# Reordered GpSimd and ScalarE work at the hand-over from the last attention sequences to the first expert steps

A Trainium2 kernel in raw Bass, reviewed for correctness before it was run.

## The reference

~~~python
import numpy as np
import jax
import jax.numpy as jnp
def _softmax(x, axis=-1):
    return jax.nn.softmax(x, axis=axis)
def _gelu(x):
    return jax.nn.gelu(x, approximate=True)
def _silu(x):
    return jax.nn.silu(x)
def _sigmoid(x):
    return jax.nn.sigmoid(x)
def _layernorm(x, axis=-1, eps=1e-05):
    m = jnp.mean(x, axis=axis, keepdims=True)
    v = jnp.var(x, axis=axis, keepdims=True)
    return (x - m) / jnp.sqrt(v + eps)
def _scatter_add(tgt, idx, src, axis=0):
    return tgt.at[idx].add(src)
def _segment_sum(src, seg, n):
    return jax.ops.segment_sum(src, seg, n)
kernel_name = 'mk_seq_postln_d1_jaxref_r8_89a4b8'
def setup_inputs(seed: int=0):
    np.random.seed(seed)
    _w = jnp.asarray
    def _L0_attn_setup():
        import jax, jax.numpy as jnp
        import numpy as np
        NUM_HEADS = 16
        EMB = 128
        DH = 64
        B, S = (4, 256)
        key = jax.random.key(seed)
        ks = jax.random.split(key, 9)
        sc = lambda fan_in: 1.0 / np.sqrt(fan_in)
        Wq = jax.random.uniform(ks[0], (NUM_HEADS, EMB, DH), minval=-sc(EMB), maxval=sc(EMB))
        Wk = jax.random.uniform(ks[1], (NUM_HEADS, EMB, DH), minval=-sc(EMB), maxval=sc(EMB))
        Wv = jax.random.uniform(ks[2], (NUM_HEADS, EMB, DH), minval=-sc(EMB), maxval=sc(EMB))
        bq = jax.random.uniform(ks[3], (NUM_HEADS, DH), minval=-sc(EMB), maxval=sc(EMB))
        bk = jax.random.uniform(ks[4], (NUM_HEADS, DH), minval=-sc(EMB), maxval=sc(EMB))
        bv = jax.random.uniform(ks[5], (NUM_HEADS, DH), minval=-sc(EMB), maxval=sc(EMB))
        Wo = jax.random.uniform(ks[6], (NUM_HEADS * DH, EMB), minval=-sc(NUM_HEADS * DH), maxval=sc(NUM_HEADS * DH))
        bo = jax.random.uniform(ks[7], (EMB,), minval=-sc(NUM_HEADS * DH), maxval=sc(NUM_HEADS * DH))
        x = jax.random.normal(ks[8], (B, S, EMB), dtype=jnp.float32)
        return {'x': x, 'Wq': Wq, 'Wk': Wk, 'Wv': Wv, 'bq': bq, 'bk': bk, 'bv': bv, 'Wo': Wo, 'bo': bo}
    _L0_attn_in = _L0_attn_setup()
    def _L0_ffn_setup():
        import jax, jax.numpy as jnp
        import numpy as np
        E = 8
        K = 2
        D = 128
        H = 4 * D
        EPS = 1e-05
        TEMP = 1.5
        key = jax.random.key(seed)
        ks = jax.random.split(key, 6)
        B, T = (2, 256)
        x = jax.random.normal(ks[0], (B, T, D), dtype=jnp.float32)
        gamma = jnp.ones((D,), dtype=jnp.float32)
        beta = jnp.zeros((D,), dtype=jnp.float32)
        router_w = jax.random.normal(ks[1], (E, D), dtype=jnp.float32) * 0.02
        W1 = jax.random.normal(ks[2], (E, D, H), dtype=jnp.float32) * 0.02
        W2 = jax.random.normal(ks[3], (E, H, D), dtype=jnp.float32) * 0.02
        return {'x': x, 'gamma': gamma, 'beta': beta, 'router_w': router_w, 'W1': W1, 'W2': W2}
    _L0_ffn_in = _L0_ffn_setup()
    _d = {'L0_attn_x': _L0_attn_in['x'], 'L0_attn_Wq': _L0_attn_in['Wq'], 'L0_attn_Wk': _L0_attn_in['Wk'], 'L0_attn_Wv': _L0_attn_in['Wv'], 'L0_attn_bq': _L0_attn_in['bq'], 'L0_attn_bk': _L0_attn_in['bk'], 'L0_attn_bv': _L0_attn_in['bv'], 'L0_attn_Wo': _L0_attn_in['Wo'], 'L0_attn_bo': _L0_attn_in['bo'], 'L0_ffn_gamma': _L0_ffn_in['gamma'], 'L0_ffn_beta': _L0_ffn_in['beta'], 'L0_ffn_router_w': _L0_ffn_in['router_w'], 'L0_ffn_W1': _L0_ffn_in['W1'], 'L0_ffn_W2': _L0_ffn_in['W2']}
    _x0 = _d['L0_attn_x']
    _d['L0_attn_x'] = jax.random.normal(jax.random.fold_in(jax.random.key(seed), 1), (32, 256, 128), dtype=_x0.dtype)
    del _x0
    return _d
def reference(L0_attn_x, L0_attn_Wq, L0_attn_Wk, L0_attn_Wv, L0_attn_bq, L0_attn_bk, L0_attn_bv, L0_attn_Wo, L0_attn_bo, L0_ffn_gamma, L0_ffn_beta, L0_ffn_router_w, L0_ffn_W1, L0_ffn_W2):
    def _L0_attn_ref(x, Wq, Wk, Wv, bq, bk, bv, Wo, bo):
        import jax, jax.numpy as jnp
        import numpy as np
        NUM_HEADS = 16
        EMB = 128
        DH = 64
        B, S = (4, 256)
        seq_len = x.shape[1]
        q = jnp.einsum('bse,hed->bhsd', x, Wq) + bq[None, :, None, :]
        k = jnp.einsum('bse,hed->bhsd', x, Wk) + bk[None, :, None, :]
        v = jnp.einsum('bse,hed->bhsd', x, Wv) + bv[None, :, None, :]
        scores = jnp.einsum('bhsd,bhtd->bhst', q, k) / jnp.sqrt(jnp.float32(DH))
        causal = jnp.tril(jnp.ones((seq_len, seq_len), dtype=bool))
        scores = jnp.where(causal[None, None, :, :], scores, -jnp.inf)
        attn = jax.nn.softmax(scores, axis=-1)
        out = jnp.einsum('bhst,bhtd->bhsd', attn, v)
        out = out.transpose(0, 2, 1, 3).reshape(x.shape[0], seq_len, NUM_HEADS * DH)
        return out @ Wo + bo
    def _L0_ffn_ref(x, gamma, beta, router_w, W1, W2):
        import jax, jax.numpy as jnp
        import numpy as np
        E = 8
        K = 2
        D = 128
        H = 4 * D
        EPS = 1e-05
        TEMP = 1.5
        res = x
        mu = jnp.mean(x, axis=-1, keepdims=True)
        var = jnp.mean(jnp.square(x - mu), axis=-1, keepdims=True)
        xn = (x - mu) * jax.lax.rsqrt(var + EPS) * gamma + beta
        logits = jnp.einsum('btd,ed->bte', xn, router_w)
        probs = jax.nn.softmax(logits / TEMP, axis=-1)
        w, idx = jax.lax.top_k(probs, K)
        wdense = jnp.sum(jax.nn.one_hot(idx, E, dtype=w.dtype) * w[..., None], axis=-2)
        h = jax.nn.silu(jnp.einsum('btd,edf->betf', xn, W1))
        y = jnp.einsum('betf,efd->betd', h, W2)
        out = jnp.einsum('bte,betd->btd', wdense, y)
        return out + res
    x = L0_attn_x
    x = _layernorm(x + _L0_attn_ref(x, L0_attn_Wq, L0_attn_Wk, L0_attn_Wv, L0_attn_bq, L0_attn_bk, L0_attn_bv, L0_attn_Wo, L0_attn_bo), axis=-1)
    x = _layernorm(x + _L0_ffn_ref(x, L0_ffn_gamma, L0_ffn_beta, L0_ffn_router_w, L0_ffn_W1, L0_ffn_W2), axis=-1)
    return x
_drawn_inputs = setup_inputs
def setup_inputs(seed=0):
    import zlib
    import numpy as np
    out = dict(_drawn_inputs(seed))
    spreads = {'L0_ffn_gamma': (1.0, 0.6), 'L0_ffn_beta': (0.0, 0.8)}
    factors = {'L0_attn_Wq': 3.209,
     'L0_attn_Wk': 3.197,
     'L0_attn_bq': 8.0,
     'L0_attn_bk': 8.0,
     'L0_attn_bo': 2.97,
     'L0_ffn_router_w': 8.0,
     'L0_ffn_W1': 8.0,
     'L0_ffn_W2': 8.0}
    for name, (base, spread) in spreads.items():
        noise = np.random.default_rng([zlib.crc32(name.encode()), seed]).standard_normal(out[name].shape)
        drawn = base * np.exp(spread * noise) if base else spread * noise
        out[name] = jnp.asarray(drawn.astype(out[name].dtype))
    for name, factor in factors.items():
        out[name] = (out[name] * factor).astype(out[name].dtype)
    return out
~~~

## The kernel before

This version passed the check below.

Parts that the change does not touch are left out, as marked.

~~~python
from contextlib import ExitStack
import concourse.bass as bass
from concourse import mybir
F32 = mybir.dt.float32
F32R = mybir.dt.float32r
BF16 = mybir.dt.bfloat16
U32 = mybir.dt.uint32
I32 = mybir.dt.int32
ALU = mybir.AluOpType
ACT = mybir.ActivationFunctionType
AX = mybir.AxisListType
P = 128
EPS = 1e-5
ROUTER_TEMP = 1.5
MASKED = -1e30
PAIRS = 8
TOP = 2
BLOCKS = 2
ROWS = BLOCKS * P
WBUFS = 4
LATER = 71
SILU_FROM = 6
FBUFS = 6
FRAW = 4
EARLY = 11
FIRST_LOAD, LOAD_EVERY = 37, 3
ROUNDER = 8388608.0
YBUFS = 4
FIN = 4
NO_TOKEN = 1e6
def postln_block(nc, x, wq, wk, wv, bq, bk, bv, wo, bo, gamma, beta, router_wt, w1, w2, out):
    SEQS, S, D = x.shape
    TILES = S // P
    HD = wq.shape[1]
    HEADS = 2 * PAIRS
    DH = HD // HEADS
    E = router_wt.shape[1]
    HID = w1.shape[1] // E
    CH = HID // P
    assert (S, D, DH, E, CH, TILES) == (256, P, 64, PAIRS, 4, 2)
    QUADS = PAIRS // 2
    LAST = SEQS * QUADS
    SCALE = DH ** -0.5
    TOKENS = SEQS * S
    CAP = TOKENS + ROWS
    TAIL = ROWS + 3 * S
    LINE = D + 5
    TOK, SLOT, GATE, MORE, KEEP = D, D + 1, D + 2, D + 3, D + 4
    NJ = (TOP * TOKENS + E * (ROWS - 1)) // ROWS
    COUNTED = 12
    NJ1 = -(-(TOP * COUNTED * S - E * (ROWS - 1)) // ROWS)
    STEPS_PER_EXPERT = -(-TOKENS // ROWS)
    FINS = TOKENS // P // FIN
    STAGES = (SEQS - COUNTED) // 2 + 1
    ENTRIES = STAGES * E
    NJ2 = NJ - NJ1
    SEQS_PER_FIN = FIN * P // S
# ... lines 58 to 60 left out
    queue = nc.dram_tensor("queue", (E * CAP + ROWS, LINE), F32, kind="Internal").ap()
    y_tok = nc.dram_tensor("y_tok", (TOP * TOKENS, D), F32, kind="Internal").ap()
    with ExitStack() as ctx:
        def sb(name, shape, dt=F32):
            return ctx.enter_context(nc.sbuf_tensor(name, shape, dt))
        def psum(name, shape):
            return ctx.enter_context(nc.psum_tensor(name, shape, F32))
        def sem(name):
            return ctx.enter_context(nc.semaphore(name))
# ... lines 70 to 376 left out
        MID = range(1, SEQS)
        LATE = range(2, SEQS)
# ... lines 379 to 470 left out
        def _(pool):
# ... lines 472 to 503 left out
            pool.memset(empty[:, :, TOK], NO_TOKEN)
            pool.affine_select(out=ident[:], in_=ident[:], compare_op=ALU.not_equal, fill=1.0, base=0,
                               pattern=[[-1, P]], channel_multiplier=1).then_inc(pool_const, 1)
            pool.affine_select(out=mask[:, 1, :], in_=mask[:, 1, :], compare_op=ALU.is_ge, fill=MASKED, base=0,
                               pattern=[[-1, P]], channel_multiplier=1)
            pool.affine_select(out=before_bf[:], in_=ones_bf[:], compare_op=ALU.is_ge, fill=0.0, base=-1,
                               pattern=[[1, P]], channel_multiplier=-1)
            pool.affine_select(out=upto[:], in_=upto[:], compare_op=ALU.is_ge, fill=0.0, base=0,
                               pattern=[[1, E], [-1, E]], channel_multiplier=0)
            pool.wait_ge(pool_const, 6)
            pool.memset(two_seqs[:], 2.0 * S).then_inc(consts_ready, 1)
            LINKS = 8
            def norm(n):
                link = lambda k: (n - 1) * LINKS + k
                par = (n - 1) % 2
                mean, var = mv[:, :, 0], mv[:, :, 1]
                pool.wait_ge(mv_done, n)
                pool.tensor_scalar(ln_b[:], var, 1.0 + EPS, EPS * EPS, ALU.mult, ALU.add).then_inc(ln_link, 1)
                pool.tensor_tensor(ln_negmean[:], mean, neg_one[:, 0:TILES], ALU.mult).then_inc(ln_link, 1)
                pool.tensor_tensor(ln_a[:], var, eps_sb[:, 0:TILES], ALU.add).then_inc(ln_link, 1)
                pool.wait_ge(ln_link, link(3))
                pool.tensor_tensor(ln_r12[:], ln_b[:], neg_half[:, 0:TILES], ALU.pow).then_inc(ln_link, 1)
                if n >= 3:
                    pool.wait_ge(tokens_sent[par], (n - 1 - par) * (TILES * TOP * 8))
                pool.tensor_tensor(z[:, par, :, TOK], z[:, par, :, TOK], two_seqs[:], ALU.add)
                pool.wait_ge(ln_link, link(4))
                pool.tensor_tensor(ln_shift_z[:], ln_negmean[:], ln_r12[:], ALU.mult).then_inc(ln_link, 1)
                pool.wait_ge(ln_link, link(5))
                for i in range(TILES):
                    ins = pool.tensor_scalar(z[:, par, i, 0:D], res[:, i, :], ln_r12[:, i:i + 1],
                                             ln_shift_z[:, i:i + 1], ALU.mult, ALU.add)
                ins.then_inc(z_done, 1)
                pool.tensor_tensor(ln_r1[:], ln_a[:], neg_half[:, 0:TILES], ALU.pow).then_inc(ln_link, 1)
                pool.tensor_tensor(ln_br[:], ln_b[:], ln_r12[:], ALU.mult).then_inc(ln_link, 1)
                pool.wait_ge(ln_link, link(6))
                pool.tensor_tensor(ln_r1neg[:], ln_r1[:], neg_two[:], ALU.mult).then_inc(ln_link, 1)
                pool.wait_ge(ln_link, link(8))
                pool.tensor_tensor(z[:, par, :, KEEP], ln_br[:], ln_r1neg[:], ALU.mult).then_inc(keep_done, 1)
            def slots(n):
                pool.wait_ge(ranks_done, n - 1)
                for i in range(TILES):
                    ins = pool.tensor_tensor(slot_part[:, i], chosen[:, i],
                                             slot_if[:, i].unsqueeze(1).to_broadcast([P, TOP, E]), ALU.mult)
                ins.then_inc(slot_part_done, 1)
                pool.wait_ge(slot_part_done, n - 1)
                half = slot_part[:].rearrange("p i k (a e) -> p (i k) a e", a=2)
                pool.tensor_tensor(slot_four[:], half[:, :, 0], half[:, :, 1], ALU.add).then_inc(slot_link, 1)
                pool.wait_ge(slot_link, (n - 2) * 2 + 1)
                half = slot_four[:].rearrange("p k (a e) -> p k a e", a=2)
                pool.tensor_tensor(slot_two[:], half[:, :, 0], half[:, :, 1], ALU.add).then_inc(slot_link, 1)
                pool.wait_ge(slot_link, (n - 2) * 2 + 2)
                pool.tensor_tensor(slot_f[:].rearrange("p i k -> p (i k)"), slot_two[:, :, 0], slot_two[:, :, 1], ALU.add
                                   ).then_inc(slot_f_done, 1)
                pool.wait_ge(slot_f_done, n - 1)
                if n >= 4:
                    pool.wait_ge(tokens_sent[n % 2], (n - 2 - n % 2) * (TILES * TOP * 8))
                pool.tensor_copy(slot_now[:, n % 2, :], slot_f[:].rearrange("p i k -> p (i k)"))
                pool.wait_ge(z_done, n - 1)
                pool.tensor_copy(z[:, n % 2, :, SLOT], slot_f[:, :, 1])
                pool.wait_ge(gates_done, n - 1)
                pool.tensor_copy(z[:, n % 2, :, GATE], gates[:, :, 0])
                pool.tensor_tensor(z[:, n % 2, :, MORE], gates[:, :, 1], gates[:, :, 0], ALU.subtract
                                   ).then_inc(slots_done, 1)
            def send_tokens(n, i):
                par = n % 2
                if i == 0:
                    pool.wait_ge(slots_done, n - 1)
                    pool.wait_ge(keep_done, n - 1)
                    if n == SEQS - 1:
                        pool.wait_ge(tails_zeroed, 16 * E)
                for k in range(TOP):
                    col = i * TOP + k
                    pool.indirect_dma_start(
                        queue, bass.IndirectOffsetOnAxis(ap=slot_now[:, par, col:col + 1], axis=0),
                        z[:, par, i, :], None).then_inc(tokens_sent[par], 16)
            def rest_of_w1(e):
                pool.wait_ge(w1_hi_done, e + 1)
                pool.tensor_tensor(weights[:, W1_LO + e * HID:W1_LO + (e + 1) * HID], w1_raw[:, e], w1_part[:, e % 2],
                                   ALU.subtract).then_inc(w1_lo_done, 1)
            def residual_input(n):
                pool.wait_ge(bo_done, 1)
                if n >= 2:
                    pool.wait_ge(res_done, n - 1)
                pool.wait_ge(x_loaded[(n - 1) % 2], ((n - 1) // 2 + 1) * 16)
                for i in range(TILES):
                    ins = pool.tensor_tensor(xb[:, i, :], x_raw[:, (n - 1) % 2, i, :], bo_sb[:], ALU.add)
                ins.then_inc(xb_done, 1)
            def round_outputs(s):
                m, first = s // QUADS, s % QUADS * 2
                pool.wait_ge(ot_done, s + 1)
                if m >= 1:
                    pool.wait_ge(out_half_ready, 2 * m - (1 if first < 4 else 0))
                pool.tensor_copy(ot_hi[:, first:first + 2, :], ot_at(s)).then_inc(ot_hi_done, 1)
            def rest_of_outputs(s):
                first = s % QUADS * 2
                pool.wait_ge(ot_hi_done, s + 1)
                pool.tensor_tensor(ot_lo[:, first:first + 2, :], ot_at(s), ot_hi[:, first:first + 2, :].bitcast(F32),
                                   ALU.subtract).then_inc(ot_lo_done, 1)
            def split_projection():
                pool.wait_ge(wo_loaded, 16)
                pool.tensor_copy(wo_hi[:], wo_sb[:]).then_inc(wo_hi_done, 1)
                pool.wait_ge(wo_hi_done, 1)
                pool.tensor_tensor(wo_lo[:], wo_sb[:], wo_hi[:].bitcast(F32), ALU.subtract).then_inc(wo_lo_done, 1)
            def step(n, q, d):
                if q in (0, 2) and n in MID:
                    round_outputs(d - 4)
                    pool.wait_ge(scores_ready, d * 2 + 1)
                    rest_of_outputs(d - 4)
                    round_outputs(d - 3)
                    rest_of_outputs(d - 3)
                if q == 0 and n - 1 in LATE:
                    slots(n - 1)
                    send_tokens(n - 1, 0)
                if q == 1 and n in MID:
                    pool.wait_ge(scores_ready, d * 2 + 1)
                    residual_input(n)
                if q == 1 and n - 1 in LATE:
                    send_tokens(n - 1, 1)
                if q == 3 and 2 <= n <= E + 1:
                    pool.wait_ge(scores_ready, d * 2 + 1)
                    rest_of_w1(n - 2)
                if q == 3 and n in MID:
                    norm(n)
            pool.wait_ge(small_loaded, 16 * 5)
            split_projection()
            sequences(step)
            pool.wait_ge(probs_done, LAST * 2)
            for s in range(LAST - 4, LAST - 2):
                round_outputs(s)
                rest_of_outputs(s)
            slots(SEQS - 1)
            send_tokens(SEQS - 1, 0)
            for s in range(LAST - 2, LAST):
                round_outputs(s)
                rest_of_outputs(s)
            residual_input(SEQS)
            send_tokens(SEQS - 1, 1)
            norm(SEQS)
            slots(SEQS)
            for i in range(TILES):
                send_tokens(SEQS, i)
            def piece_power(f):
                par = f % 2
                pool.wait_ge(g_a_done, f + 1)
                if f >= 2:
                    pool.wait_ge(g_out_done, f - 1)
                pool.tensor_tensor(g_r[:, par], g_a[:, par], neg_half[:], ALU.pow).then_inc(g_r_done, 1)
            def rest_of_expert_weights(j):
                if j == NJ1:
                    pool.wait_ge(table_done, 1)
                pool.wait_ge(m_z_ready, (j - 1) * 2)
                col = pool.value_load(tab_w[0:1, j:j + 1], min_val=0, max_val=(E - 1) * HID)
                pool.tensor_copy(m_w1[:, j % 2, 1], weights[:, bass.ds(col + W1_LO, HID)].bitcast(F32)
                                 ).then_inc(m_w_lo_done, 1)
            for j in range(NJ):
                if LATER <= j + 2 < NJ:
                    rest_of_expert_weights(j + 2)
                if j == 9:
                    slots(SEQS + 1)
                    for i in range(TILES):
                        send_tokens(SEQS + 1, i)
                if j - 2 in load_at[:EARLY - 1]:
                    piece_power(load_at.index(j - 2))
                pool.wait_ge(m_dest_done, j + 1)
                pool.wait_ge(m_rows_done, j + 1)
                for i in range(BLOCKS):
                    pool.indirect_dma_start(
                        y_tok, bass.IndirectOffsetOnAxis(ap=m_dest[:, j % (2 * YBUFS), i:i + 1], axis=0),
                        m_y[:, j % YBUFS, i, :], None, bounds_check=TOP * TOKENS - 1, oob_is_err=False
                    ).then_inc(m_y_sent[j % YBUFS], 16)
            piece_power(EARLY - 1)
            for f in range(FINS - EARLY):
                par = f % 2
                pool.wait_ge(f_a_done, f + 1)
                if f >= 2:
                    pool.wait_ge(f_out_done, f - 1)
                pool.tensor_tensor(f_r[:, par], f_a[:, par], neg_half[:], ALU.pow).then_inc(f_r_done, 1)
                pool.wait_ge(f_r_done, f + 1)
                pool.tensor_tensor(f_shift[:, par], f_negmean[:, par], f_r[:, par], ALU.mult).then_inc(f_shift_done, 1)
        @block.scalar
        def _(act):
            act.dma_start(bq_raw[:], bq).then_inc(bq_loaded, 16)
            act.dma_start(bk_sb[:], bk).then_inc(bk_loaded, 16)
            for dst, src in ((bv_sb, bv), (bo_sb, bo), (gamma_sb, gamma), (beta_sb, beta), (rw_sb, router_wt)):
                act.dma_start(dst[:], src).then_inc(small_loaded, 16)
            def evacuate_qk(d, pair):
                c = d % QUADS * 2 + pair
                act.wait_ge(qk_ready, d * 2 + pair + 1)
                act.activation(qk[:, pair, 0, :], ps_a[:, pair, 0:S], ACT.Identity, bias=bq_sb[:, c:c + 1])
                act.activation(qk[:, pair, 1, :], ps_a[:, pair, S:2 * S], ACT.Identity, bias=bk_sb[:, c:c + 1]
                               ).then_inc(qk_done, 1)
            def evacuate_second_v(count, half):
                act.wait_ge(v_ready, count)
                act.activation(v[:, 1, half * 512:(half + 1) * 512], second_v_at(count)[:], ACT.Copy).then_inc(v_second_done, 1)
            def exponentials(d, pair, h):
                row = probs[:, d % 2, pair, h, :]
                act.wait_ge(wide_max_done, d * 4 + pair * 2 + h + 1)
                act.activation(row[:, 0:2 * P], row[:, 0:2 * P], ACT.Exp, scale=-1.0,
                               bias=neg_max[:, pair, h, 0:1], accum_out=sums[:, d % 2, pair, h, 0:1])
                act.wait_ge(max_done, d * 4 + pair * 2 + h + 1)
                act.activation(row[:, 2 * P:3 * P], row[:, 2 * P:3 * P], ACT.Exp, scale=-1.0,
                               bias=neg_max[:, pair, h, 1:2], accum_out=sums[:, d % 2, pair, h, 1:2]
                               ).then_inc(exp_done, 1)
            act.wait_ge(xt_ready, 1)
            act.activation(xt_hi[:, 0, :], ps_f[:, 0:S], ACT.Copy).then_inc(xt_hi_done, 1)
            def round_weights(half, i):
                cols = slice(half * 512, (half + 1) * 512)
                act.wait_ge(attn_w_loaded[half * 3 + i], 16)
                act.activation(wqkv_hi[:, i, cols], wqkv_raw[:, i, cols], ACT.Copy, scale=SCALE if i == 0 else 1.0
                               ).then_inc(attn_w_hi, 1)
            for i in range(3):
                round_weights(0, i)
            act.wait_ge(bk_loaded, 16)
            act.wait_ge(biases_ready, 1)
            evacuate_qk(0, 0)
            evacuate_qk(0, 1)
            act.wait_ge(small_loaded, 16 * 5)
            for i in range(3):
                round_weights(1, i)
            def router_exponentials(n):
                act.wait_ge(r_diff_done, n - 1)
                act.activation(r_exp[:], r_diff[:], ACT.Exp, scale=1.0 / ROUTER_TEMP).then_inc(r_exp_done, 1)
            def copy_outputs(s):
                act.wait_ge(o_ready, s + 1)
                if 2 <= s < LAST - 2:
                    act.wait_ge(ot_lo_done, s - 1)
                act.activation(ot_at(s).rearrange("p c t -> p (c t)"), outputs_at(s)[:], ACT.Copy
                               ).then_inc(ot_done, 1)
            def copy_projection(n):
                act.wait_ge(out_half_ready, 2 * n)
                if n >= 2:
                    act.wait_ge(proj_ready, n - 1)
                act.activation(out_t[:], ps_f[:, 0:S], ACT.Copy).then_inc(out_t_done, 1)
            def round_input(n):
                act.wait_ge(xt_ready, n + 2)
                act.activation(xt_hi[:, (n + 1) % 2, :], ps_b[:, 0:S], ACT.Copy).then_inc(xt_hi_done, 1)
            def first_pt(d):
                act.wait_ge(pt_first_ready, d)
                act.activation(pt[:, (d - 1) % 2, 0], ps_s[:, 0, :, 0:3 * P], ACT.Copy).then_inc(pt_first_done, 1)
            def step(n, q, d):
                if q == 1 and n in LATE:
                    router_exponentials(n)
                if q == 2 and n + 1 < SEQS:
                    round_input(n)
                if d < LAST:
                    for h in range(2):
                        exponentials(d, 0, h)
                if q == 0 and n in MID:
                    evacuate_second_v(n * 4, 1)
                if d == LAST - 1:
                    copy_outputs(d - 3)
                if d < LAST:
                    for h in range(2):
                        exponentials(d, 1, h)
                if d >= 3 and q in (1, 3) and d < LAST - 1:
                    copy_outputs(d - 3)
                if d == LAST - 1:
                    copy_outputs(d - 2)
                if d == LAST - 1:
                    first_pt(d)
                    act.wait_ge(zt_ready, n)
                    act.activation(xnt[:], ps_f[:, 0:S], ACT.Identity, scale=gamma_sb[:, 0:1],
                                   bias=beta_sb[:, 0:1]).then_inc(xnt_done, 1)
                if d + 1 < LAST:
                    evacuate_qk(d + 1, 0)
                if 1 <= d < LAST - 1 and q < 3:
                    first_pt(d)
                if q == 2 and n in MID:
                    copy_projection(n)
                if q == 3 and d < LAST - 1:
                    act.wait_ge(pt_second_ready, d)
                    act.activation(pt[:, (d - 1) % 2, 1], ps_s[:, 1, :, 0:3 * P], ACT.Copy).then_inc(pt_second_done, 1)
                if d + 1 < LAST:
                    evacuate_qk(d + 1, 1)
                if q == 3 and 1 <= n < SEQS - 1:
                    act.wait_ge(zt_ready, n)
                    act.activation(xnt[:], ps_b[:, 0:S], ACT.Identity, scale=gamma_sb[:, 0:1], bias=beta_sb[:, 0:1]
                                   ).then_inc(xnt_done, 1)
                if 3 <= d < LAST - 1 and q in (1, 3):
                    copy_outputs(d - 2)
                if q == 2 and n == SEQS - 1:
                    evacuate_second_v(n * 4 + 4, 1)
                if q == 3 and 1 <= n <= E:
                    e = n - 1
                    act.wait_ge(w1_loaded, 16)
                    if e >= 2:
                        act.wait_ge(w1_stored[e % 2], e // 2 * 16)
                        act.wait_ge(w1_lo_done, e - 1)
                    act.activation(w1_part[:, e % 2].bitcast(F32R), w1_raw[:, e], ACT.Copy).then_inc(w1_hi_done, 1)
                if q == 0 and n < SEQS:
                    evacuate_second_v(n * 4 + 2, 0)
            sequences(step)
            def affine(j):
                act.wait_ge(m_xt_ready, j + 1)
                if j >= 2:
                    act.wait_ge(m_xlo_done, j - 1)
                    act.wait_ge(m_z_ready, (j - 1) * 2)
                act.activation(m_xf[:, j % 2, :], ps_a[:, 0, 0:ROWS], ACT.Identity, scale=gamma_sb[:, 0:1],
                               bias=beta_sb[:, 0:1]).then_inc(m_xnt_done, 1)
                act.wait_ge(m_xnt_done, j + 1)
                act.activation(m_xhi[:, j % 2, :], m_xf[:, j % 2, :], ACT.Copy).then_inc(m_xhi_done, 1)
            def expert_weights(j):
                if j in (0, NJ1):
                    act.wait_ge(first_table_done if j == 0 else table_done, 1)
                if j == 0:
                    for par in range(2):
                        act.wait_ge(w1_stored[par], E // 2 * 16)
                    act.wait_ge(w1_lo_done, E)
                if j >= 2:
                    act.wait_ge(m_z_ready, (j - 1) * 2)
                col = act.value_load(tab_w[0:1, j:j + 1], min_val=0, max_val=(E - 1) * HID)
                ins = act.activation(m_w1[:, j % 2, 0], w1_hi[:, bass.ds(col, HID)], ACT.Copy)
                if j < LATER:
                    ins = act.activation(m_w1[:, j % 2, 1], weights[:, bass.ds(col + W1_LO, HID)].bitcast(F32), ACT.Copy)
                ins.then_inc(m_w_hi_done, 1)
            affine(0)
            expert_weights(0)
            first_pt(LAST)
            copy_outputs(LAST - 2)
            for j in range(NJ):
                if 1 <= j < NJ - 1:
                    affine(j + 1)
                for half in range(2):
                    act.wait_ge(m_z_ready, j * 2 + half + 1)
                    if j < SILU_FROM:
                        act.activation(m_tanh[j % 2][:, 2 * half:2 * half + 2, :], hidden_at(j, half), ACT.Tanh, scale=0.5
                                       ).then_inc(m_tanh_done, 1)
                    else:
                        act.activation(m_h[:, j % 2, 2 * half:2 * half + 2, :], hidden_at(j, half), ACT.Silu
                                       ).then_inc(m_silu_done, 1)
                if j == 0:
                    copy_outputs(LAST - 1)
                    affine(1)
                    expert_weights(1)
                    router_exponentials(SEQS)
                if j + 2 < NJ:
                    expert_weights(j + 2)
                if j == 1:
                    copy_projection(SEQS)
                if j == 3:
                    act.wait_ge(zt_ready, SEQS)
                    act.activation(xnt[:], ps_f[:, 0:S], ACT.Identity, scale=gamma_sb[:, 0:1],
                                   bias=beta_sb[:, 0:1]).then_inc(xnt_done, 1)
                if j == 5:
                    router_exponentials(SEQS + 1)
            for f in range(FINS - EARLY):
                act.wait_ge(f_shift_done, f + 1)
                act.wait_ge(f_out_stored[(f + EARLY) % FBUFS], (f + EARLY) // FBUFS * 16)
                for i in range(FIN if f < FINS - EARLY - 1 else FIN // 2):
                    cols = slice(i * D, (i + 1) * D)
                    src = f_sum(f)[:, cols] if f < FINS - EARLY - 1 else last_sum(i)
                    ins = act.activation(f_norm[:, (f + EARLY) % FBUFS, cols], src, ACT.Identity,
                                         scale=f_r[:, f % 2, i:i + 1], bias=f_shift[:, f % 2, i:i + 1])
                ins.then_inc(f_out_done if f < FINS - EARLY - 1 else f_last_out_done[0], 1)
        @block.vector
        def _(dve):
            def rest_of_weights(half, i):
                cols = slice(half * 512, (half + 1) * 512)
                dve.wait_ge(attn_w_hi, half * 3 + i + 1)
                if i == 0:
                    ins = dve.scalar_tensor_tensor(out=wqkv_lo[:, 0, cols], in0=wqkv_raw[:, 0, cols], scalar=SCALE,
                                                   in1=wqkv_hi[:, 0, cols].bitcast(F32), op0=ALU.mult, op1=ALU.subtract)
                else:
                    ins = dve.tensor_tensor(wqkv_lo[:, i, cols], wqkv_raw[:, i, cols], wqkv_hi[:, i, cols].bitcast(F32),
                                            ALU.subtract)
                ins.then_inc(attn_w_lo, 1)
            def rest_of_xt(count, par):
                dve.wait_ge(xt_hi_done, count)
                dve.tensor_tensor(xt_lo[:, par, :], (ps_f if count == 1 else ps_b)[:, 0:S], xt_hi[:, par, :].bitcast(F32), ALU.subtract
                                  ).then_inc(xt_lo_done, 1)
            dve.wait_ge(bq_loaded, 16)
            dve.tensor_scalar(bq_sb[:], bq_raw[:], SCALE, None, ALU.mult).then_inc(biases_ready, 1)
            rest_of_xt(1, 0)
            rest_of_weights(0, 0)
            rest_of_weights(0, 1)
            rest_of_weights(0, 2)
            dve.wait_ge(small_loaded, 16 * 5)
            dve.tensor_copy(bv_wide[:], bv_sb[:].unsqueeze(2).to_broadcast([P, PAIRS, P])).then_inc(bv_wide_done, 1)
            links = 0
            def link(ins):
                nonlocal links
                ins.then_inc(t_link, 1)
                links += 1
                dve.wait_ge(t_link, links)
            def cumulate(steps):
                link(dve.tensor_tensor(t_cumpart[:], steps.unsqueeze(1).to_broadcast([P, E, E]), upto[:], ALU.mult))
                link(dve.tensor_reduce(t_cum[:], t_cumpart[:], AX.X, ALU.add))
            def past_experts(first, last):
                n = last - first
                link(dve.tensor_tensor(t_past[:, 0:n], t_cum[:].unsqueeze(1).to_broadcast([P, n, E]),
                                       step_no[:, 0:n].unsqueeze(2).to_broadcast([P, n, E]), ALU.is_le))
            def count_experts(first, last):
                link(dve.tensor_reduce(t_expert[:, first:last], t_past[:, 0:last - first], AX.X, ALU.add))
            def find_offsets(first, last):
                n = last - first
                link(dve.tensor_tensor(t_part[:, 0:n], t_past[:, 0:n], t_jump[:].unsqueeze(1).to_broadcast([P, n, E]),
                                       ALU.mult))
                link(dve.tensor_reduce(t_offset[:, first:last], t_part[:, 0:n], AX.X, ALU.add))
            def first_table(part):
                if part == 0:
                    link(dve.tensor_tensor(t_used[:], t_count[:].unsqueeze(2).to_broadcast([P, E, STEPS_PER_EXPERT]),
                                           step_rows[:].unsqueeze(1).to_broadcast([P, E, STEPS_PER_EXPERT]), ALU.is_ge))
                if part == 1:
                    link(dve.tensor_reduce(t_steps[:], t_used[:], AX.X, ALU.add))
                if part == 2:
                    cumulate(t_steps[:])
                    link(dve.tensor_scalar(t_jump[:], t_steps[:], -float(ROWS), float(CAP), ALU.mult, ALU.add))
                if part == 3:
                    past_experts(0, NJ1)
                if part == 4:
                    count_experts(0, NJ1)
                if part == 5:
                    find_offsets(0, NJ1)
                    link(dve.scalar_tensor_tensor(out=t_row[:, 0:NJ1], in0=step_no[:, 0:NJ1], scalar=float(ROWS),
                                                  in1=t_offset[:, 0:NJ1], op0=ALU.mult, op1=ALU.add))
                if part == 6:
                    dve.tensor_scalar(tab_w[:, 0:NJ1], t_expert[0:1, 0:NJ1], float(E - 1), float(HID), ALU.min, ALU.mult)
                    dve.tensor_scalar(tab_x[:, 0:NJ1], t_row[0:1, 0:NJ1], float(E * CAP), None, ALU.min
                                      ).then_inc(first_table_done, 1)
            def second_table(part):
                ends = t_ends[:, 1:ENTRIES + 1].rearrange("p (a b) -> p a b", a=STAGES)
                starts = t_ends[:, 0:ENTRIES].rearrange("p (a b) -> p a b", a=STAGES)
                def by_stage(row):
                    return row.unsqueeze(1).to_broadcast([P, STAGES, E])
                if part == 0:
                    dve.memset(t_ends[:, 0:1], 0.0)
                    link(dve.tensor_scalar(t_limit[:, 1:E + 1], t_cum[:], float(NJ1), None, ALU.min))
                    link(dve.tensor_tensor(t_stage[:, 0, :], t_limit[:, 1:E + 1], t_limit[:, 0:E], ALU.subtract))
                    dve.wait_ge(ranks_done, SEQS)
                    link(dve.tensor_tensor(t_blocks, next_slot[:, COUNTED:SEQS + 1:2, :], by_stage(expert_base[:]),
                                           ALU.subtract))
                    link(dve.tensor_scalar(t_blocks, t_blocks, (ROWS - 1) / 2.0, 1.0 / ROWS, ALU.add, ALU.mult))
                    link(dve.tensor_scalar(t_blocks, t_blocks, ROUNDER, None, ALU.add))
                    link(dve.scalar_tensor_tensor(out=t_stage[:, 1:STAGES + 1, :], in0=t_blocks, scalar=ROUNDER,
                                                  in1=by_stage(t_stage[:, 0, :]), op0=ALU.subtract, op1=ALU.max))
                if part == 1:
                    link(dve.tensor_tensor(t_prepart, t_stage.unsqueeze(2).to_broadcast([P, STAGES + 1, E, E]),
                                           upto[:].unsqueeze(1).to_broadcast([P, STAGES + 1, E, E]), ALU.mult))
                    link(dve.tensor_reduce(t_prefix, t_prepart, AX.X, ALU.add))
                if part == 2:
                    link(dve.tensor_tensor(t_rest, t_prefix[:, 0:STAGES, E - 1:E].to_broadcast([P, STAGES, E]),
                                           t_prefix[:, 0:STAGES, :], ALU.subtract))
                    link(dve.scalar_tensor_tensor(out=ends, in0=t_prefix[:, 1:STAGES + 1, :], scalar=-float(NJ1),
                                                  in1=t_rest, op0=ALU.add, op1=ALU.add))
                    link(dve.tensor_tensor(t_from, t_stage[:, 0:STAGES, :], starts, ALU.subtract))
                    link(dve.scalar_tensor_tensor(out=t_from, in0=t_from, scalar=float(ROWS), in1=by_stage(base_low[:]),
                                                  op0=ALU.mult, op1=ALU.add))
                    link(dve.tensor_scalar(t_in, starts, row_no[:, 0:1], None, ALU.is_le))
                    link(dve.scalar_tensor_tensor(out=t_in, in0=ends, scalar=row_no[:, 0:1], in1=t_in,
                                                  op0=ALU.is_gt, op1=ALU.mult))
                if part == 3:
                    link(dve.scalar_tensor_tensor(out=t_value, in0=t_from, scalar=pos_rows[:, 0:1], in1=t_in,
                                                  op0=ALU.add, op1=ALU.mult))
                    link(dve.tensor_reduce(t_pair[:, 0:1], t_value.rearrange("p a b -> p (a b)"), AX.X, ALU.add))
                    link(dve.tensor_tensor(t_value, t_in, by_stage(expert_col[:]), ALU.mult))
                    link(dve.tensor_reduce(t_pair[:, 1:2], t_value.rearrange("p a b -> p (a b)"), AX.X, ALU.add))
                    link(dve.tensor_scalar(t_pair[:, 0:1], t_pair[:, 0:1], float(E * CAP), None, ALU.add))
                    dve.tensor_scalar(t_diag[:, 0, :], ident[:, 0:NJ2], t_pair[:, 0:1], None, ALU.mult)
                    dve.tensor_scalar(t_diag[:, 1, :], ident[:, 0:NJ2], t_pair[:, 1:2], None, ALU.mult
                                      ).then_inc(diag_done, 1)
                if part == 4:
                    dve.wait_ge(table_ready, 1)
                    link(dve.tensor_copy(t_rowi[:], ps_f[:, 0:NJ2]))
                    dve.tensor_copy(tab_w[:, NJ1:NJ], ps_f[0:1, NJ2:2 * NJ2])
# ... lines 968 to 1646 left out
def kernel(L0_attn_x, L0_attn_Wq, L0_attn_Wk, L0_attn_Wv, L0_attn_bq, L0_attn_bk, L0_attn_bv, L0_attn_Wo,
# ... lines 1648 to 1670 left out
    for name, a in ins.items():
        a = np.ascontiguousarray(a)
        arrays["in_" + name] = a
        args.append(nc.dram_tensor("in_" + name, a.shape, mybir.dt.from_np(a.dtype), kind="ExternalInput").ap())
    shape = arrays["in_x"].shape
    out = nc.dram_tensor("out_x", shape, F32, kind="ExternalOutput").ap()
# ... lines 1677 to 1680 left out
~~~

## The change

The change shortens the critical path around the end of attention. On GpSimd the last four output roundings and the last residual input now come first, so the final projection can start sooner. The slot computation and token sends of sequence `SEQS - 1` follow, interleaved with `norm(SEQS)` so that the last normalisation does not wait behind a second pair of scatter descriptors. On ScalarE the weights of expert step 1 are copied ahead of the last output copy and `affine(1)`, so that step 1 has its weights earlier.

~~~diff
--- before.py
+++ after.py
@@ -630,16 +630,16 @@
             pool.wait_ge(probs_done, LAST * 2)
             for s in range(LAST - 4, LAST - 2):
                 round_outputs(s)
                 rest_of_outputs(s)
-            slots(SEQS - 1)
-            send_tokens(SEQS - 1, 0)
             for s in range(LAST - 2, LAST):
                 round_outputs(s)
                 rest_of_outputs(s)
             residual_input(SEQS)
+            slots(SEQS - 1)
+            send_tokens(SEQS - 1, 0)
+            norm(SEQS)
             send_tokens(SEQS - 1, 1)
-            norm(SEQS)
             slots(SEQS)
             for i in range(TILES):
                 send_tokens(SEQS, i)
             def piece_power(f):
@@ -831,11 +831,11 @@
                     else:
                         act.activation(m_h[:, j % 2, 2 * half:2 * half + 2, :], hidden_at(j, half), ACT.Silu
                                        ).then_inc(m_silu_done, 1)
                 if j == 0:
+                    expert_weights(1)
                     copy_outputs(LAST - 1)
                     affine(1)
-                    expert_weights(1)
                     router_exponentials(SEQS)
                 if j + 2 < NJ:
                     expert_weights(j + 2)
                 if j == 1:
~~~

## The check

The check is the build for the chip, then a run in the instruction-level simulator with its race detector on. The run must end, and the outputs must be finite and agree with the reference within bounds. The ways it can end:

A. it passes
B. a data race: two accesses to the same memory (SBUF, PSUM or DRAM) that nothing orders, a PSUM bank conflict among them
C. a semaphore race: a wait that different increments can meet, or an increment or clear that is not ordered with a wait and can change what the wait sees
D. deadlock or hang: instructions wait on each other for ever, whether the build finds the cycle, the simulator stops, or the run times out
E. NaN or inf turns up in an output or on the way
F. wrong values: finite, but they differ from the reference by more than the check allows
G. a read of memory that was never written or still holds another tile's data, or an access out of bounds
H. the build refuses the kernel: no space, an operand or instruction that the hardware rules do not allow, or a check of the builder such as low-precision accumulation
I. the chip stops the program with an error

## The review, before the run

**Buffer `z` and semaphores `tokens_sent` (least trusted).** `norm(n)` writes `z[:, par]` with `par = (n - 1) % 2`. `send_tokens(n, i)` reads `z[:, n % 2, i, :]` as the source of its scatter DMAs. The old contents are protected in `norm` by `pool.wait_ge(tokens_sent[par], (n - 1 - par) * (TILES * TOP * 8))`.

The input shape gives SEQS = 32, and TILES = TOP = 2.
- `norm(32)` has par = 1 and waits for `tokens_sent[1] >= (32 - 1 - 1) * 32 = 960`.
- Each `send_tokens(n, i)` issues two DMAs of 16, so a sequence contributes 64 over both values of i.
- In `step`, `n - 1 in LATE` with n up to 31 sends sequences 2 to 30. The odd ones are 3, 5, …, 29: 14 sequences, 896.
- `send_tokens(31, 0)` raises the most that can arrive to 928.
- `send_tokens(31, 1)` supplies the last 32 and reaches exactly 960.

Before the change both halves of sequence 31 were issued ahead of `norm(SEQS)`. Now the order is `send_tokens(SEQS - 1, 0)`, `norm(SEQS)`, `send_tokens(SEQS - 1, 1)`. All three sit on the one in-order GpSimd stream.

The wait for 960 therefore stands in front of the only DMAs that can raise the count above 928. No other engine increments this semaphore in the code shown; sequence 33, the next odd one, is sent much later at `j == 9`. GpSimd cannot pass this point.

The formula agrees with earlier trips. `norm(3)` waits for 2 * 32 = 64, which is all of sequence 2. In the loop, `send_tokens(n - 1, 1)` runs at q == 1 and `norm(n)` at q == 3, so the sends precede the wait there. Only the rewritten tail breaks that order.

The wait is needed: `norm(32)` writes both tiles of `z[:, 1]`, and `send_tokens(31, 1)` still has to read tile 1. Without it, rows of sequence 31 would be overwritten.

**What stops.** The three `ln_link` operations before the wait and the pow after them can issue. `z_done` and `keep_done` for count 32 never arrive, nor do the sends of sequences 31 (second half), 32 and 33. The GpSimd expert loop, which issues the `y_tok` scatters, never starts. Other engines run until they need GpSimd and then stop.

**Earlier GpSimd roundings.** `round_outputs(126)` and `(127)` wait for `ot_done`, which needs ScalarE's `copy_outputs(LAST - 1)` after step 0's two `m_z_ready` waits. Step 0 uses the first table, built from `COUNTED = 12` sequences, so it should not need sequence 31's tokens. The omitted vector and tensor code could hold a second cycle through `slots(SEQS - 1)`, but that would also be a hang.

**`out_half_ready`.** s = 126 and 127 both need 62, as before. `residual_input(32)` still comes once, after the roundings.

**`slots(31)`.** Its waits (`ranks_done`, `z_done`, `gates_done` at 30) concern sequences already normalised. `tokens_sent[1] >= (31 - 2 - 1) * 32 = 896` is covered by sequences 3 to 29. Safe.

**`slots(32)`.** It waits on `tokens_sent[0] >= 30 * 32 = 960`, met by the 15 even sequences 2 to 30. It would pass if reached.

**ScalarE `expert_weights(1)`.** For j = 1 there is no reuse wait, and `m_w1[:, 1]` gets its first expert weights. The table was awaited in `expert_weights(0)`. `m_w_hi_done` is still incremented in step order. `affine(1)` writes a different buffer and counter. Safe.

**Shapes, dtypes, numerics, PSUM banks.** No operand or instruction changed, so the build has nothing new to refuse. The block comes before any wrong output could be compared.

A 0.02, B 0.01, C 0.01, D 0.94, E 0.00, F 0.01, G 0.01, H 0.00, I 0.00.

Forecast: D.

## The result

The version deadlocked.

~~~text
DeadlockException: Deadlock detected!
simulate(): machine quiescent with 14 timeline(s) still parked — deadlock:
  core 0 I-15974: parked on SemWait { wait: SyncWait { sync_type: semaphore, id: 194, ant_name: Some("m_rows_ready"), wait_mode: sem_ge_imm, wait_value: Some(3), wait_reg: None }, receive_overhead_ns: 11 }
  core 0 I-26742: parked on SemWait { wait: SyncWait { sync_type: semaphore, id: 179, ant_name: Some("z_done"), wait_mode: sem_ge_imm, wait_value: Some(32), wait_reg: None }, receive_overhead_ns: 12 }
  core 0 I-4105: parked on SemWait { wait: SyncWait { sync_type: semaphore, id: 114, ant_name: Some("tokens_sent_odd"), wait_mode: sem_ge_imm, wait_value: Some(960), wait_reg: None }, receive_overhead_ns: 35 }
  core 0 I-4107: parked on DeviceAcquire { device: Engine { engine: Pool, component: WAIT_STAGE }, role: OTHER, parts: DeviceParts { mask: 65535, mode: 0 } }
  core 0 I-4109: parked on DeviceAcquire { device: Engine { engine: Pool, component: WAIT_STAGE }, role: OTHER, parts: DeviceParts { mask: 65535, mode: 0 } }
  core 0 I-4110: parked on DeviceAcquire { device: Engine { engine: Pool, component: WAIT_STAGE }, role: OTHER, parts: DeviceParts { mask: 65535, mode: 0 } }
  core 0 I-4111: parked on DeviceAcquire { device: Engine { engine: Pool, component: WAIT_STAGE }, role: OTHER, parts: DeviceParts { mask: 65535, mode: 0 } }
  core 0 I-4112: parked on DeviceAcquire { device: Engine { engine: Pool, component: WAIT_STAGE }, role: OTHER, parts: DeviceParts { mask: 65535, mode: 0 } }
  core 0 I-4114: parked on DeviceAcquire { device: Engine { engine: Pool, component: WAIT_STAGE }, role: OTHER, parts: DeviceParts { mask: 65535, mode: 0 } }
  core 0 I-4116: parked on DeviceAcquire { device: Engine { engine: Pool, component: WAIT_STAGE }, role: OTHER, parts: DeviceParts { mask: 65535, mode: 0 } }
  core 0 I-4118: parked on DeviceAcquire { device: Engine { engine: Pool, component: WAIT_STAGE }, role: OTHER, parts: DeviceParts { mask: 65535, mode: 0 } }
  core 0 I-413: parked on SemWait { wait: SyncWait { sync_type: semaphore, id: 205, ant_name: Some("m_gate_done"), wait_mode: sem_ge_imm, wait_value: Some(5), wait_reg: None }, receive_overhead_ns: 0 }
  core 0 I-8911: parked on SemWait { wait: SyncWait { sync_type: semaphore, id: 141, ant_name: Some("zt_ready"), wait_mode: sem_ge_imm, wait_value: Some(32), wait_reg: None }, receive_overhead_ns: 8 }
  core 0 I-8914: parked on DeviceAcquire { device: Engine { engine: Activation, component: WAIT_STAGE }, role: OTHER, parts: DeviceParts { mask: 65535, mode: 0 } }
  Core 0: PL waits for an instruction of its own.
[cut]
~~~

## The repair

A later version passed the same check. Against the failing version:

~~~diff
--- before.py
+++ after.py
@@ -631,20 +631,20 @@
             for s in range(LAST - 4, LAST - 2):
                 round_outputs(s)
                 rest_of_outputs(s)
             for s in range(LAST - 2, LAST):
                 round_outputs(s)
                 rest_of_outputs(s)
             residual_input(SEQS)
             slots(SEQS - 1)
             send_tokens(SEQS - 1, 0)
+            send_tokens(SEQS - 1, 1)
             norm(SEQS)
-            send_tokens(SEQS - 1, 1)
             slots(SEQS)
             for i in range(TILES):
                 send_tokens(SEQS, i)
             def piece_power(f):
                 par = f % 2
                 pool.wait_ge(g_a_done, f + 1)
                 if f >= 2:
                     pool.wait_ge(g_out_done, f - 1)
                 pool.tensor_tensor(g_r[:, par], g_a[:, par], neg_half[:], ALU.pow).then_inc(g_r_done, 1)
~~~

## Why

**The fault.** In the rewritten GpSimd tail, the wait in `norm(SEQS)` stands ahead of the sends that must meet it:

- `send_tokens(SEQS - 1, 0)`
- `norm(SEQS)`
- `send_tokens(SEQS - 1, 1)`

All three are on GpSimd's one instruction stream. Inside `norm`, with n = 32 and `par = (n - 1) % 2` = 1, stands `pool.wait_ge(tokens_sent[par], (n - 1 - par) * (TILES * TOP * 8))`. That is `tokens_sent[1] >= 30 * 32 = 960`.

**The count.** One call of `send_tokens` issues TOP = 2 DMAs of 16, so it adds 32. The loop in `step` sends both halves of sequences 2 to 30. The odd ones are 3, 5, …, 29: 14 sequences, 14 * 64 = 896. `send_tokens(31, 0)` lifts the count to 928. The next 32 in code order come from `send_tokens(31, 1)`, which the code places after the waiter. Sequence 33 also adds to `tokens_sent[1]`, but later still, at `j == 9`.

**Who waits for whom.** The waiter comes first in code order, the instruction that would release it second. GpSimd waits on its own later instruction, so no other engine can break the cycle.

**The message.** I-4105 is parked on `tokens_sent_odd` with value 960, and the eight ids listed from I-4107 to I-4118 are parked on the Pool `WAIT_STAGE` behind it. In the code shown, `slots(33)` also asks for 960 on this semaphore, `(33 - 2 - 1) * 32`, but it lies beyond `norm(32)` on the stream and cannot be reached first.

The wait on `z_done` at 32 fits: the 32nd increment comes from `norm(32)`, after the blocked wait. It cannot be the one in `slots(33)`, since GpSimd never gets there, so it belongs to another engine in lines left out. The wait on `zt_ready` at 32 matches ScalarE's `act.wait_ge(zt_ready, SEQS)` at `j == 3`. That `zt_ready` depends on `z_done` is an inference, as the increment is not shown. The code around `m_rows_ready` and `m_gate_done` is also left out; those waits are taken as consequences, because the repair touches none of them.

**The repair.** It moves one line: `send_tokens(SEQS - 1, 1)` goes back ahead of `norm(SEQS)`. Both halves are then issued before the wait, the count reaches 960, and the wait can be met. The wait and its threshold are unchanged. `norm(32)` still holds its writes to `z[:, 1]` until sequence 31's scatters have finished reading, so this cures the fault and does not silence the check.

**What had nothing to do with it.** The repaired version keeps the other moves and passes: the last roundings and `residual_input(SEQS)` ahead of `slots(SEQS - 1)`, and ScalarE's `expert_weights(1)` ahead of `copy_outputs(LAST - 1)`.

**Not settled.** The part of the message shown does not print the value `tokens_sent_odd` had reached. 928 is counted from the code. Removing the wait in place of moving the send was not run; by the code it would let `norm(32)` overwrite tile 1 of `z[:, 1]` before its send.

## On a chip

A chip would hang too, because the missing increment is behind the wait in the same program; this was not run on a chip. The Trainium skill's "PSUM — Partial Sum Buffer" describes the GpSimd queue as strict FIFO, and "Debugging Trainium Hangs" lists unsatisfiable semaphore waits as a cause of hangs, which end in an execution timeout.

## The review in hindsight

The review named the fault and the letter. The deciding step was to put numbers on both sides of one wait: 960 required, 896 from the loop plus 32 from `send_tokens(31, 0)`, and the last 32 issued later on the same stream. Its predicted stop is the one the tool reports, down to the semaphore and the value.

It also asked whether the wait was needed, and found that `send_tokens(31, 1)` still has to read tile 1 of `z[:, 1]`. That points to moving the send, as the repair does, and not to weakening the wait.

One statement is imprecise. It says `round_outputs(126)` and `(127)` both need `copy_outputs(LAST - 1)` after step 0's `m_z_ready` waits. For s = 126 the wait is `ot_done >= 127`, and `copy_outputs(LAST - 2)` stands before ScalarE's expert loop, so only s = 127 depends on step 0's `m_z_ready` waits. This did not affect the forecast.

Its reservation about a second cycle through the later `slots(SEQS - 1)` is closed by the passing repair, which keeps that order.

## What to carry to other kernels

When calls are reordered within one engine's stream, expand each helper and list the waits inside it, then check that every increment a wait needs is issued earlier on that stream or by an engine that can still run. Count the threshold with real numbers at the changed trip, especially in an unrolled tail that repeats a loop's work in another order. A buffer-reuse wait inside a producer forbids moving that producer ahead of the last reader of the old contents on the same stream; move the reader back and leave the wait in place.
